# A change to a kernel

A Trainium2 kernel in raw Bass. Each change is traced through the code before it is run; then its result is given, and at the end why.

## The inputs

From the reference program:

~~~python
kernel_name = 'mk_adaln_d1_jaxref_r4_1b4b87'
~~~

The reference program's inputs, by name, type and shape:

~~~text
L0_attn_x: float32 [8, 512, 512]
L0_attn_Wk: float32 [512, 512]
L0_attn_Wv: float32 [512, 512]
L0_attn_Wr: float32 [512, 512]
L0_attn_Wo: float32 [512, 512]
L0_attn_time_decay: float32 [16, 32]
L0_attn_time_first: float32 [16, 32]
L0_ffn_w_gate_up: float32 [4096, 512]
L0_ffn_w_proj: float32 [512, 2048]
L0_c: float32 [8, 512]
L0_wmod: float32 [512, 3072]
~~~

## The kernel

This version passes the check below. Parts that the changes do not touch are left out, as marked.

~~~python
import math
from contextlib import ExitStack
import concourse.bass as bass
from concourse import mybir
F32 = mybir.dt.float32
F32R = mybir.dt.float32r
BF16 = mybir.dt.bfloat16
ALU = mybir.AluOpType
ACT = mybir.ActivationFunctionType
P = 128
B = 8
T = 512
D = 512
HID = 2048
KD = D // P
TT = T // P
GROUP = 64
NJ = HID // P
N_GU = KD * (2 * HID // 512)
N_PIECES = N_GU + NJ
HOLD_A, HOLD_B = 24, 5
PPB = N_PIECES // B
LN_EPS = 1e-5
DEN_EPS = 1e-6
W_MIN, W_MAX = math.exp(-10.0), math.exp(10.0)
RMS_EPS = 2.0 ** -23
SCALE_MIN = 1.0011717677116394e-08
TERNARY_EDGE = 257.0 / 512.0
SA, CA, GA, SB, CB, GB = range(6)
COL_SA, COL_CA, COL_SB, COL_CB = (4 * n for n in range(4))
def piece_gu(k, h):
    return k * (2 * HID // 512) + h // 512, h % 512
def attn_ffn_block(nc, x, w_attn, pieces, c_t, wmod, decay_in, first_in, out):
    gates_dram = nc.dram_tensor("gates_scratch", (2, B, D), F32, kind="Internal").ap()
    x2_dram = nc.dram_tensor("x2_scratch", (B, T, D), F32, kind="Internal").ap()
    x_v = x.rearrange("b (t p) d -> b p t d", p=P)
    x2_v = x2_dram.rearrange("b (t p) d -> b p t d", p=P)
    out_v = out.rearrange("b (t p) d -> b p t d", p=P)
    w_attn_v = w_attn.rearrange("w (k p) n -> w p k n", p=P)
    wmod_v = wmod.rearrange("(k p) (m n) -> m p k n", p=P, n=D)
    with ExitStack() as ctx:
        def sem(name):
            return ctx.enter_context(nc.semaphore(name))
        def keep(name, shape, dt, stack=ctx):
            return stack.enter_context(nc.sbuf_tensor(name, shape, dt))
        bank = [ctx.enter_context(nc.psum_tensor(f"bank{n}", [P, 512], F32)) for n in range(8)]
        with ExitStack() as early:
            keep("gap0", [P, 12, 512], F32, early)
            gates = keep("gates", [P, 2, 512], F32, early)
            gate_signs = keep("gate_signs", [P, 2, 512], F32, early)
            mod_rows = keep("mod_rows", [P, 4, 512], F32, early)
            keep("gap1", [P, 4, 512], F32, early)
            wmod_sb = keep("wmod_sb", [P, 6, KD, 512], F32, early)
        wq = keep("wq", [P, N_PIECES, 512], F32R)
        xn = keep("xn", [P, TT, D], F32)
        h_t = keep("h_t", [P, KD, T], F32)
        rw = [keep(f"rw{n}", [P, KD, T], F32) for n in range(2)]
        xres = keep("xres", [P, TT, D], F32)
        mod_cols = keep("mod_cols", [P, 16, B], F32)
        ident = keep("ident", [P, P], F32)
        group_mean = keep("group_mean", [P, P], BF16)
        ones = keep("ones", [P, 4], F32)
        minus_half = keep("minus_half", [P, TT], F32)
        decay = keep("decay", [P, KD], F32)
        first = keep("first", [P, KD], F32)
        c_cols = keep("c_cols", [P, KD, B], F32)
        c_silu = keep("c_silu", [P, KD, B], F32)
        ln_st = keep("ln_st", [P, TT, 6], F32)
        ln_mv = keep("ln_mv", [P, 5, TT], F32)
        ln_mean = keep("ln_mean", [P, TT], F32)
        ln_ve = keep("ln_ve", [P, TT], F32)
        rstd = keep("rstd", [P, TT], F32)
        ms = keep("ms", [P, TT], F32)
        inv = keep("inv", [P, TT], F32)
# ... lines 75 to 90 left out
        ga_rows = keep("ga_rows", [P, D], F32, phase1)
# ... lines 92 to 100 left out
        gb_rows = keep("gb_rows", [P, D], F32, phase2)
        phase2.close()
        x2 = [h_t, rw[0]]
        yt2 = xres
        cols_in = sem("cols_in")
        c_in = sem("c_in")
        x0_in = [sem(f"x0_in{t}") for t in range(TT)]
        wmod_chunk_in = [[sem(f"wmod_in{m}_{k}") for k in range(KD)] for m in (SA, CA)]
        wmod_in = {m: sem(f"wmod_in{m}") for m in (SB, CB, GA, GB)}
        wa_in = [sem(f"wa_in{n}") for n in range(4)]
        raw_in = [sem(f"raw_in{n}") for n in range(2)]
        xn_in = sem("xn_in")
        xres_in = sem("xres_in")
        gates_out = sem("gates_out")
        ga_in = sem("ga_in")
        x2_out = sem("x2_out")
        x2_in = sem("x2_in")
        gb_in = sem("gb_in")
        out_out = sem("out_out")
        consts = sem("consts")
        ident_zero = sem("ident_zero")
        mean_zero = sem("mean_zero")
        silu_c = sem("silu_c")
        decay1 = sem("decay1")
        decay_ready = sem("decay_ready")
        mod_filled = sem("mod_filled")
        mod_read = sem("mod_read")
        gate_step = sem("gate_step")
        ln_stats = sem("ln_stats")
        ln_step = sem("ln_step")
        ln_var = sem("ln_var")
        ln_rstd = sem("ln_rstd")
        xn_ready = sem("xn_ready")
        t1_filled = sem("t1_filled")
# ... lines 135 to 147 left out
        y_filled = sem("y_filled")
        y_read = sem("y_read")
# ... lines 150 to 174 left out
        KVR_BANKS = [(0, 1, 2), (4, 5, 6)]
        WO_BANKS = (2, 0, 1, 2)
        WO_BANKS_END = (7, 4, 5, 6)
        T1_BANKS = (4, 5, 6, 7)
        MEAN_BANK = 3
        def batches(eng, one):
            one(0, 0, True, False)
            with eng.Fori(0, B // 2 - 1) as pair:
                one(pair * 2 + 1, 1, False, False)
                one(pair * 2 + 2, 0, False, False)
            one(B - 1, 1, False, True)
        def at(i):
            return bass.ds(i, 1)
        PER_BATCH = NJ + 3
        def slot_chunk(i, j, is_first, is_last):
            before = 1 if (j >= 2 or is_first) else 0
            if not is_last:
                before += (j > 11) + (j > 13)
            return i * PER_BATCH + (1 + j + before)
        def slot_ssq(i):
            return i * PER_BATCH + 3
        def slot_rows(i, half):
            return i * PER_BATCH + (14 if half == 0 else 17)
        SLOT_SSQ_END = B * PER_BATCH + 1 - 2
        block = ctx.enter_context(nc.Block())
        @block.sync
        def _(sp):
            sp.dma_start(c_cols[:], c_t).then_inc(c_in, 16)
            def load_wmod_chunks(m, chunks):
                for k in chunks:
                    sp.dma_start(wmod_sb[:, m, k], wmod_v[m, :, k]).then_inc(wmod_chunk_in[m][k], 16)
            load_wmod_chunks(SA, (0, 1))
            for t in range(TT):
# ... lines 208 to 215 left out
            for q in range(2):
                sp.dma_start(raw[:, q], pieces[q]).then_inc(raw_in[q], 16)
            def rows_of(rows, i):
                return rows[i] if isinstance(i, int) else rows[at(i)].rearrange("a p t d -> p (a t) d")
            def tile_of(rows, i, t):
                return rows[i, :, t] if isinstance(i, int) else rows[at(i), :, t].rearrange("a p d -> p (a d)")
            def gate_of(g, i):
                row = gates_dram[g, i:i + 1, :] if isinstance(i, int) else gates_dram[g, at(i), :]
                return row.broadcast_to([P, D])
            def load_later(n):
                if n < 4:
                    m = (SB, CB, GA, GB)[n]
                    sp.dma_start(wmod_sb[:, m], wmod_v[m]).then_inc(wmod_in[m], 16)
                elif n == 4:
                    sp.dma_start(wa[:, 3], w_attn_v[3]).then_inc(wa_in[3], 16)
                else:
                    sp.dma_start(xres[:], x_v[0]).then_inc(xres_in, 16)
            def load_pieces(i, is_first, is_last):
                for n in range(PPB):
                    if is_last and n + 2 >= PPB:
                        break
                    sp.wait_ge(sign_ready, i * PPB + n + 1)
                    if isinstance(i, int):
                        src = pieces[i * PPB + n + 2]
                    else:
                        src = pieces[at(i * PPB + (n + 2))].rearrange("a p n -> p (a n)")
                    sp.dma_start(raw[:, n % 2], src).then_inc(raw_in[n % 2], 16)
                    if is_first:
                        load_later(n)
            def store_x2(i):
                for t in range(TT):
                    sp.wait_ge(x2_ready, i * TT + t + 1)
                    sp.dma_start(tile_of(x2_v, i, t), xres[:, t]).then_inc(x2_out, 16)
            def attention(i, parity, is_first, is_last):
                if not is_last:
                    sp.wait_ge(t1_filled, (i + 1) * KD)
                    sp.dma_start(xn[:], rows_of(x_v, i + 1)).then_inc(xn_in, 16)
                load_pieces(i, is_first, is_last)
                if is_first:
                    sp.wait_ge(gate_step, 4)
                    sp.dma_start(gates_dram.rearrange("g b d -> b g d"),
                                 gates[0:B]).then_inc(gates_out, 16)
                    sp.wait_ge(gates_out, 16)
                    sp.dma_start(ga_rows[:], gate_of(0, 0)).then_inc(ga_in, 16)
                    return
                if is_last:
                    sp.wait_ge(y_filled, (B - 1) * TT + 1)
                    sp.dma_start(x2[0][:], x2_v[0]).then_inc(x2_in, 16)
                store_x2(i - 1)
                sp.wait_ge(x2_out, i * TT * 16)
                sp.dma_start(xres[:], rows_of(x_v, i)).then_inc(xres_in, 16)
                sp.wait_ge(y_read, (i + 1) * TT)
                sp.dma_start(ga_rows[:], gate_of(0, i)).then_inc(ga_in, 16)
            batches(sp, attention)
            store_x2(B - 1)
            sp.wait_ge(x2_out, B * TT * 16)
            sp.wait_ge(wq_ready, N_PIECES)
            sp.dma_start(gb_rows[:], gate_of(1, 0)).then_inc(gb_in, 16)
            def store_out(i, parity):
                for t in range(TT):
                    sp.wait_ge(out_ready, i * TT + t + 1)
                    sp.dma_start(tile_of(out_v, i, t), x2[parity][:, t]).then_inc(out_out, 16)
            def ffn(i, parity, is_first, is_last):
                if not is_first:
                    sp.wait_ge(out_read, i * TT)
                    sp.dma_start(gb_rows[:], gate_of(1, i)).then_inc(gb_in, 16)
                    store_out(i - 1, 1 - parity)
                    if not is_last:
                        sp.wait_ge(out_out, i * TT * 16)
                if not is_last:
                    sp.dma_start(x2[1 - parity][:], rows_of(x2_v, i + 1)).then_inc(x2_in, 16)
            batches(sp, ffn)
            store_out(B - 1, 1)
            sp.wait_ge(out_out, B * TT * 16)
        @block.tensor
        def _(pe):
            def modulation(m, into, filled):
                if m not in (SA, CA):
                    pe.wait_ge(wmod_in[m], 16)
                for k in range(KD):
                    if m in (SA, CA):
                        pe.wait_ge(wmod_chunk_in[m][k], 16)
                    mm = nc.tensor.matmul(bank[into][0:B, :], c_silu[:, k, :], wmod_sb[:, m, k, :],
                                          start=(k == 0), stop=(k == KD - 1))
                mm.then_inc(filled, 1)
            def mod_columns(row, into):
                for c in range(2 * KD):
                    mm = nc.tensor.transpose(bank[into][:, c * B:(c + 1) * B],
                                             mod_rows[0:B, row + c // KD, (c % KD) * P:(c % KD + 1) * P],
                                             ident[0:B, 0:B])
                mm.then_inc(mod_filled, 1)
            def transpose_rows(k, into):
                for t in range(TT):
                    mm = nc.tensor.transpose(bank[into][:, t * P:(t + 1) * P], xn[:, t, k * P:(k + 1) * P], ident[:])
                return mm
            def rows_1(chunks=range(KD)):
                for k in chunks:
                    transpose_rows(k, T1_BANKS[k]).then_inc(t1_filled, 1)
            def mean_of_groups(i, n):
                pe.wait_ge(abs_ready, i * PPB + n + 1)
                if not (isinstance(i, int) and i == 0 and n == 0):
                    pe.wait_ge(mean_read, i * PPB + n)
                nc.tensor.matmul(bank[MEAN_BANK][:], group_mean[:], q_abs[:, n % 2, :],
                                 start=True, stop=True).then_inc(mean_filled, 1)
            def project_out(i, parity, t, banks=WO_BANKS):
                for k in range(KD):
                    mm = nc.tensor.matmul(bank[banks[t]][:], rw[parity][:, k, t * P:(t + 1) * P], wa[:, 3, k, :],
                                          start=(k == 0), stop=(k == KD - 1))
                mm.then_inc(y_filled, 1)
            def attention(i, parity, is_first, is_last):
                for c in range(KD):
# ... lines 327 to 329 left out
                    for w in range(3):
                        if is_first and c == 0 and w == 0:
                            pe.wait_ge(mod_read, 3)
                        if is_first and c == 0:
                            pe.wait_ge(wa_in[w], 16)
                        if c == 0 and not is_first:
                            pe.wait_ge(y_read, (i - 1) * TT + w + 2)
                        for k in range(KD):
                            if c == 0 and w == 0:
                                pe.wait_ge(ht_ready, i * KD + k + 1)
                            mm = nc.tensor.matmul(bank[KVR_BANKS[c % 2][w]][:], wa[:, w, k, c * P:(c + 1) * P],
                                                  h_t[:, k, :], start=(k == 0), stop=(k == KD - 1))
                        mm.then_inc(kvr_filled, 1)
                        tile = 3 * c + w
                        if tile % 2 == 1:
                            mean_of_groups(i, tile // 2)
                pe.wait_ge(kv_read, i * KD + 3)
                pe.wait_ge(er_ready, i * KD + 3)
                if is_first:
                    modulation(SB, WO_BANKS[0], y_filled)
                    modulation(CB, WO_BANKS[1], y_filled)
                    modulation(GA, WO_BANKS[2], y_filled)
                    pe.wait_ge(y_read, 2)
                    pe.wait_ge(mean_read, PPB)
                    mod_columns(2, MEAN_BANK)
                    pe.wait_ge(kv_read, (i + 1) * KD)
                    pe.wait_ge(er_ready, (i + 1) * KD)
                    pe.wait_ge(xn_ready, (i + 2) * TT)
                    rows_1()
                    pe.wait_ge(y_read, 1)
                    modulation(GB, WO_BANKS[3], y_filled)
                    pe.wait_ge(mod_read, 4)
                    pe.wait_ge(wa_in[3], 16)
                    return
                pe.wait_ge(rw_ready, i * KD)
                if is_last:
                    project_out(i - 1, 1 - parity, 0, WO_BANKS_END)
                    pe.wait_ge(kv_read, (i + 1) * KD)
# ... lines 368 to 377 left out
                project_out(i - 1, 1 - parity, 2)
                pe.wait_ge(y_read, i * TT + 1)
                project_out(i - 1, 1 - parity, 3)
            def hold_clock(count):
                for _ in range(count):
                    nc.tensor.matmul(bank[MEAN_BANK][:, 0:P], group_mean[:], group_mean[:], start=True, stop=True)
            pe.wait_ge(consts, 5)
            hold_clock(HOLD_A)
            pe.wait_ge(silu_c, 1)
            modulation(SA, 0, mod_filled)
            modulation(CA, 1, mod_filled)
            pe.wait_ge(xn_ready, TT)
            rows_1((0, 1))
            pe.wait_ge(mod_read, 2)
            mod_columns(0, 2)
            rows_1((2, 3))
# ... lines 394 to 438 left out
            def ffn(i, parity, is_first, is_last):
                if is_first:
                    pe.wait_ge(wq_ready, N_PIECES)
                pe.wait_ge(pair_read, 2 if is_first else slot_rows(i - 1, 1) + 1)
                for j in range(NJ):
                    s = slot_chunk(i, j, is_first, is_last)
                    sp_ = (parity + slot_chunk(0, j, is_first, is_last)) % 2
                    up(s, sp_, parity, j)
                    if j >= 2:
                        if j == 2 and is_first:
                            pe.wait_ge(y_read, (B + 1) * TT)
                        if j == 2 and not is_first:
                            pe.wait_ge(out_read, i * TT)
                        down(i, j - 2)
                    elif not is_first:
                        down(i - 1, NJ - 2 + j)
                    if j == 1 and not is_first:
                        sum_squares(i - 1, slot_ssq(i), (parity + 3) % 2, 1 - parity)
                    if not is_last and j in (11, 13):
                        half = (j - 11) // 2
                        if half == 0:
                            pe.wait_ge(xn_ready, (B + 2 + i) * TT)
                        wait_pair(slot_rows(i, half))
                        rows_2(slot_rows(i, half), (parity + (14, 17)[half]) % 2, half)
# ... lines 463 to 482 left out
        def _(act):
            def modulate(b, k):
                act.wait_ge(t1_filled, b * KD + k + 1)
                nc.scalar.activation(h_t[:, k, :], bank[T1_BANKS[k]][:], ACT.Identity,
                                     scale=mod_col(COL_CA + k, b), bias=mod_col(COL_SA + k, b)
                                     ).then_inc(ht_ready, 1)
            def abs_and_sign(i, n):
                act.wait_ge(raw_in[n % 2], (i * (PPB // 2) + n // 2 + 1) * 16)
                if not (isinstance(i, int) and i == 0 and n < 2):
                    act.wait_ge(wq_ready, i * PPB + n - 1)
                nc.scalar.activation(q_abs[:, n % 2, :], raw[:, n % 2, :], ACT.Abs).then_inc(abs_ready, 1)
                nc.scalar.activation(q_sign[:, n % 2, :], raw[:, n % 2, :], ACT.Sign).then_inc(sign_ready, 1)
            act.wait_ge(c_in, 16)
            nc.scalar.activation(c_silu[:], c_cols[:], ACT.Silu).then_inc(silu_c, 1)
            act.wait_ge(cols_in, 32)
            nc.scalar.activation(decay[:], decay[:], ACT.Exp).then_inc(decay1, 1)
            nc.scalar.activation(first[:], first[:], ACT.Exp).then_inc(decay_ready, 1)
            act.wait_ge(decay1, 1)
            nc.scalar.activation(decay[:], decay[:], ACT.Exp, scale=-1.0).then_inc(decay_ready, 1)
            act.wait_ge(mod_read, 3)
            for k in range(KD):
                modulate(0, k)
            abs_and_sign(0, 0)
            def attention(i, parity, is_first, is_last):
                for c in range(KD):
                    for w in range(3):
                        if w == 0:
                            act.wait_ge(kvr_filled, i * 12 + 3 * c + 1)
                            if not (is_first and c < 2):
                                act.wait_ge(kv_read, i * KD + c - 1)
                            nc.scalar.activation(kw[:, c % 2, :], bank[KVR_BANKS[c % 2][0]][:],
                                                 ACT.Exp).then_inc(exp_ready, 1)
                        if w == 2:
                            act.wait_ge(kvr_filled, i * 12 + 3 * c + 3)
                            if not (is_first and c < 2):
                                act.wait_ge(prod_done, i * KD + c - 1)
                            nc.scalar.activation(er[:, c % 2, :], bank[KVR_BANKS[c % 2][2]][:], ACT.Exp,
                                                 scale=-1.0).then_inc(er_ready, 1)
                        tile = 3 * c + w
                        if tile % 2 == 1:
                            n = tile // 2
                            act.wait_ge(mean_filled, i * PPB + n + 1)
                            if not (is_first and n == 0):
                                act.wait_ge(scale_ready, i * PPB + n)
                            nc.scalar.activation(q_mean[:], bank[MEAN_BANK][:], ACT.Copy).then_inc(mean_read, 1)
                            if n + 1 < PPB:
                                abs_and_sign(i, n + 1)
                            elif not is_last:
                                abs_and_sign(i + 1, 0)
                if not is_last:
                    for k in range(KD):
                        modulate(i + 1, k)
# ... lines 535 to 543 left out
            def ffn(i, parity, is_first, is_last):
                for j in range(NJ):
                    s = slot_chunk(i, j, is_first, is_last)
                    sp_ = (parity + slot_chunk(0, j, is_first, is_last)) % 2
                    act.wait_ge(pair_filled, s + 1)
                    nc.scalar.activation(sg[:, j % 2, :], bank[2 * sp_][:], ACT.Silu).then_inc(silu_ready, 1)
                    act.wait_ge(pair_read, s + 1)
                    wait_hid_used(act, i, j, is_first)
                    nc.scalar.activation(hid_s[:, j % 2, 0, :], hid[:, j % 2, :], ACT.Copy).then_inc(hi_ready, 1)
                    if j == 0:
                        nc.scalar.activation(ssq[:, parity, :], hid[:, 0, :], ACT.Square).then_inc(sq_ready, 1)
                    else:
                        if j == 1 and not is_first:
                            act.wait_ge(ssq_ready, i * (NJ - 1))
                        if j >= 3:
                            act.wait_ge(ssq_ready, i * (NJ - 1) + j - 2)
                        nc.scalar.activation(hid_sq[:, j % 2, :], hid[:, j % 2, :], ACT.Square).then_inc(sq_ready, 1)
                    if not is_last and j in (11, 13):
                        rows_hi(i + 1, (j - 11) // 2, 1 - parity)
            batches(act, ffn)
        @block.vector
        def _(dve):
            nc.vector.memset(minus_half[:], -0.5).then_inc(consts, 1)
            nc.vector.memset(ones[:], 1.0).then_inc(consts, 1)
            nc.vector.memset(group_mean[:], 0.0).then_inc(mean_zero, 1)
            dve.wait_ge(mean_zero, 1)
            nc.vector.memset(group_mean[0:GROUP, 0:GROUP], 1.0 / GROUP).then_inc(consts, 1)
            nc.vector.memset(group_mean[GROUP:P, GROUP:P], 1.0 / GROUP).then_inc(consts, 1)
            def take_part(row, into, filled, count, read):
                dve.wait_ge(filled, count)
                nc.vector.tensor_scalar(mod_rows[0:B, row, :], bank[into][0:B, :], float(row % 2), None,
                                        ALU.add).then_inc(read, 1)
            def take_columns(col, into, count):
                dve.wait_ge(mod_filled, count)
                nc.vector.tensor_copy(mod_cols[:, col:col + 2 * KD, :].rearrange("p c b -> p (c b)"),
                                      bank[into][:, 0:2 * KD * B]).then_inc(mod_read, 1)
            def stats(b, rows):
                for t in range(TT):
                    if isinstance(b, int) and b == 0:
                        dve.wait_ge(x0_in[t], 16)
                    nc.vector.bn_stats(ln_st[:, t, :], rows[:, t, :]).then_inc(ln_stats, 1)
                mean_e, m2_e, mean_o, m2_o = (ln_st[:, :, n] for n in (1, 2, 4, 5))
                dve.wait_ge(ln_stats, (b + 1) * TT)
                nc.vector.tensor_tensor(ln_mv[:, 0, :], mean_e, mean_o, ALU.add).then_inc(ln_step, 1)
                nc.vector.tensor_tensor(ln_mv[:, 1, :], mean_e, mean_o, ALU.subtract).then_inc(ln_step, 1)
                nc.vector.tensor_tensor(ln_mv[:, 2, :], m2_e, m2_o, ALU.add).then_inc(ln_step, 1)
                dve.wait_ge(ln_step, b * 6 + 3)
                nc.vector.tensor_scalar(ln_mean[:], ln_mv[:, 0, :], 0.5, None, ALU.mult).then_inc(ln_step, 1)
                nc.vector.scalar_tensor_tensor(out=ln_mv[:, 3, :], in0=ln_mv[:, 1, :], scalar=0.25,
                                               in1=ln_mv[:, 1, :], op0=ALU.mult, op1=ALU.mult).then_inc(ln_step, 1)
                nc.vector.tensor_scalar(ln_mv[:, 4, :], ln_mv[:, 2, :], 1.0 / D, LN_EPS,
                                        ALU.mult, ALU.add).then_inc(ln_step, 1)
                dve.wait_ge(ln_step, b * 6 + 6)
                nc.vector.tensor_tensor(ln_ve[:], ln_mv[:, 3, :], ln_mv[:, 4, :], ALU.add).then_inc(ln_var, 1)
            def normalize(b, rows):
                dve.wait_ge(ln_rstd, b + 1)
                for t in range(TT):
                    nc.vector.tensor_scalar(xn[:, t, :], rows[:, t, :], ln_mean[:, t:t + 1], rstd[:, t:t + 1],
                                            ALU.subtract, ALU.mult).then_inc(xn_ready, 1)
            stats(0, xn)
            normalize(0, xn)
            take_part(0, 0, mod_filled, 1, mod_read)
            take_part(1, 1, mod_filled, 2, mod_read)
            take_columns(COL_SA, 2, 3)
            dve.wait_ge(decay_ready, 2)
            def clip(i, c):
                dve.wait_ge(exp_ready, i * KD + c + 1)
                nc.vector.tensor_scalar(kw[:, c % 2, :], kw[:, c % 2, :], W_MIN, W_MAX,
                                        ALU.max, ALU.min).then_inc(clip_done, 1)
            def recur(i, c):
                n = i * KD + c + 1
                dve.wait_ge(clip_done, n)
                nc.vector.tensor_tensor(kw[:, c % 2, 0:1], kw[:, c % 2, 0:1], first[:, c:c + 1],
                                        ALU.mult).then_inc(first_done, 1)
                dve.wait_ge(first_done, n)
                nc.vector.tensor_tensor_scan(den[:], decay[:, c:c + 1].to_broadcast([P, T]), kw[:, c % 2, :], 0.0,
                                             ALU.mult, ALU.add).then_inc(den_done, 1)
                dve.wait_ge(kvr_filled, i * 12 + 3 * c + 2)
                nc.vector.tensor_tensor(wv[:], bank[KVR_BANKS[c % 2][1]][:], kw[:, c % 2, :],
                                        ALU.mult).then_inc(kv_read, 1)
                dve.wait_ge(den_done, n)
                nc.vector.tensor_scalar(den[:], den[:], DEN_EPS, None, ALU.add).then_inc(den_eps, 1)
                dve.wait_ge(kv_read, n)
                nc.vector.tensor_tensor_scan(num[:], decay[:, c:c + 1].to_broadcast([P, T]), wv[:], 0.0,
                                             ALU.mult, ALU.add).then_inc(num_done, 1)
            def finish(i, c, parity):
                n = i * KD + c + 1
                dve.wait_ge(er_ready, n)
                dve.wait_ge(den_eps, n)
                nc.vector.scalar_tensor_tensor(out=prod[:], in0=er[:, c % 2, :], scalar=1.0, in1=den[:],
                                               op0=ALU.add, op1=ALU.mult).then_inc(prod_done, 1)
                dve.wait_ge(prod_done, n)
                nc.vector.reciprocal(prod[:], prod[:]).then_inc(rec_done, 1)
                dve.wait_ge(rec_done, n)
                dve.wait_ge(num_done, n)
                nc.vector.tensor_tensor(rw[parity][:, c, :], num[:], prod[:], ALU.mult).then_inc(rw_ready, 1)
            def quantize_abs(i, n, is_first):
                q = i * PPB + n
                a, s, value = q_abs[:, n % 2, :], q_scale[:, n % 2, :], q_val[:, n % 2, :]
                dve.wait_ge(mean_read, q + 1)
                if not (is_first and n < 2):
                    dve.wait_ge(wq_ready, q - 1)
                nc.vector.tensor_scalar(s, q_mean[:], SCALE_MIN, None, ALU.max).then_inc(scale_ready, 1)
                dve.wait_ge(scale_ready, q + 1)
                dve.wait_ge(abs_ready, q + 1)
                nc.vector.tensor_tensor(value, s, a, ALU.subtract).then_inc(rest_ready, 1)
                nc.vector.scalar_tensor_tensor(out=q_mask[:, n % 2, :], in0=s, scalar=TERNARY_EDGE, in1=a,
                                               op0=ALU.mult, op1=ALU.is_lt).then_inc(mask_ready, 1)
                dve.wait_ge(rest_ready, q + 1)
                nc.vector.tensor_tensor(value, a, value, ALU.add).then_inc(value_ready, 1)
            def take_y(i, banks=WO_BANKS, tiles=range(TT)):
                dve.wait_ge(ga_in, (i + 1) * 16)
                for t in tiles:
                    dve.wait_ge(y_filled, (i + 1) * TT + t + 1)
                    if t > 0 or isinstance(i, int) and i > 0:
                        dve.wait_ge(x2_ready, i * TT + t)
                    nc.vector.tensor_tensor(yt1[:], bank[banks[t]][:], ga_rows[:], ALU.mult).then_inc(y_read, 1)
            def attention(i, parity, is_first, is_last):
                for c in range(KD):
                    for w in range(3):
                        if w == 0:
                            if c > 0:
                                finish(i, c - 1, parity)
                            clip(i, c)
                        if w == 1:
                            recur(i, c)
                        tile = 3 * c + w
                        if tile % 2 == 1:
                            quantize_abs(i, tile // 2, is_first)
                        if w == 1 and c == 1 and not is_last:
                            dve.wait_ge(xn_in, (i + 1) * 16)
                            stats(i + 1, xn)
                        if w == 1 and c == 2 and not is_last:
                            normalize(i + 1, xn)
                finish(i, KD - 1, parity)
                if is_first:
                    take_part(2, WO_BANKS[0], y_filled, 1, y_read)
                    take_part(3, WO_BANKS[1], y_filled, 2, y_read)
                    for g in range(2):
                        dve.wait_ge(y_filled, g + 3)
                        nc.vector.tensor_copy(gates[0:B, g, :], bank[WO_BANKS[g + 2]][0:B, :]).then_inc(y_read, 1)
                        if g == 0:
                            take_columns(COL_SB, MEAN_BANK, 4)
                    gate, sign = gates[0:B], gate_signs[0:B]
                    dve.wait_ge(y_read, 4)
                    nc.vector.tensor_scalar(sign, gate, 0.0, 2.0, ALU.is_ge, ALU.mult).then_inc(gate_step, 1)
                    dve.wait_ge(gate_step, 1)
                    nc.vector.tensor_scalar(sign, sign, -1.0, None, ALU.add).then_inc(gate_step, 1)
                    dve.wait_ge(gate_step, 2)
                    nc.vector.tensor_tensor(gate, gate, sign, ALU.mult).then_inc(gate_step, 1)
                    dve.wait_ge(gate_step, 3)
                    nc.vector.scalar_tensor_tensor(out=gate, in0=gate, scalar=0.25, in1=sign,
                                                   op0=ALU.max, op1=ALU.mult).then_inc(gate_step, 1)
                elif not is_last:
                    take_y(i - 1)
            batches(dve, attention)
            take_y(B - 2, WO_BANKS_END, (0,))
            dve.wait_ge(x2_in, 16)
            stats(B, x2[0])
            normalize(B, x2[0])
            take_y(B - 2, WO_BANKS_END, (1, 2, 3))
            def rows_lo(b, half, s, sp_, parity):
# ... lines 706 to 708 left out
                for n in range(2):
                    k = 2 * half + n
                    nc.vector.tensor_scalar(h2f[:, n, :], bank[2 * sp_ + n][:], mod_col(COL_CB + k, b),
                                            mod_col(COL_SB + k, b), ALU.mult, ALU.add).then_inc(h2f_ready, 1)
                for n in range(2):
                    k = 2 * half + n
# ... lines 715 to 737 left out
            def ffn(i, parity, is_first, is_last):
                for j in range(NJ):
                    g = i * NJ + j
                    s = slot_chunk(i, j, is_first, is_last)
                    sp_ = (parity + slot_chunk(0, j, is_first, is_last)) % 2
                    dve.wait_ge(silu_ready, g + 1)
                    if not (is_first and j < 2):
                        dve.wait_ge(sq_ready, g - 1)
                    nc.vector.tensor_tensor(hid[:, j % 2, :], bank[2 * sp_ + 1][:], sg[:, j % 2, :],
                                            ALU.mult).then_inc(pair_read, 1)
                    dve.wait_ge(hi_ready, g + 1)
                    wait_hid_used(dve, i, j, is_first)
                    nc.vector.tensor_tensor(hid_s[:, j % 2, 1, :], hid[:, j % 2, :],
                                            hid_s[:, j % 2, 0, :].bitcast(F32), ALU.subtract).then_inc(lo_ready, 1)
                    if is_first and j < 2:
                        take_y(B - 1, WO_BANKS_END, (2 + j,))
                    if j == 1 and not is_first:
                        take_out(i - 1)
                        mean_square(slot_ssq(i), (parity + 3) % 2)
                    if j == 2 and not is_first:
                        add_residual(i - 1, 1 - parity)
                    if not is_last and j == 8:
                        dve.wait_ge(x2_in, (i + 2) * 16)
                        stats(i + (B + 1), x2[1 - parity])
                    if not is_last and j == 9:
                        normalize(i + (B + 1), x2[1 - parity])
                    if not is_last and j in (11, 13):
                        half = (j - 11) // 2
                        rows_lo(i + 1, half, slot_rows(i, half), (parity + (14, 17)[half]) % 2, 1 - parity)
# ... lines 767 to 799 left out
            def attention(i, parity, is_first, is_last):
                for n in range(PPB):
                    quantize(i, n)
                    if n == 1 and not is_last:
                        root(i + 1)
                if is_last:
                    root(B)
                if not is_first:
                    add_x(i - 1)
# ... lines 809 to 813 left out
            def ffn(i, parity, is_first, is_last):
                for j in range(1, NJ):
                    if j == 2 and not is_first:
                        inverse_rms(i - 1, slot_ssq(i))
                    pool.wait_ge(sq_ready, i * NJ + j + 1)
                    if j > 1:
                        pool.wait_ge(ssq_ready, i * (NJ - 1) + j - 1)
                    nc.gpsimd.tensor_tensor(ssq[:, parity, :], ssq[:, parity, :], hid_sq[:, j % 2, :],
                                            ALU.add).then_inc(ssq_ready, 1)
                    if j == 9 and not is_last:
                        root(i + (B + 1))
            batches(pool, ffn)
            inverse_rms(B - 1, SLOT_SSQ_END)
def kernel(L0_attn_x, L0_attn_Wk, L0_attn_Wv, L0_attn_Wr, L0_attn_Wo, L0_attn_time_decay, L0_attn_time_first,
# ... lines 828 to 845 left out
    args = [nc.dram_tensor(n, a.shape, mybir.dt.from_np(a.dtype), kind="ExternalInput").ap() for n, a in arrays.items()]
    out = nc.dram_tensor("out", (B, T, D), F32, kind="ExternalOutput").ap()
# ... lines 848 to 851 left out
~~~

## The check

Each version is built for the chip and then run in the instruction-level simulator with its race detector on. The run must end, and the outputs must be finite and agree with the reference within bounds. A version can fail by a data race, a semaphore race, a deadlock, NaN or inf, wrong values, a read of memory that it has not written, or a refusal by the build. The simulator fills memory that was never written with NaN and refuses most reads of bytes that still belong to an earlier tile. The race detector takes semaphore waits and drains, with what follows from them, as order. Queue order serves between TensorE's matmuls and transposes, except in the row-tile case below; on another engine it does not order a compute instruction's write after an earlier compute instruction's read, whatever the distance. It also counts as data races, when nothing orders them, two engines on one PSUM bank and 32-partition quadrant, reads included; two matmuls from different row tiles of one tiling mode into one bank and quadrant; and two Pool instructions in which different Q7 cores both read or both write the same 16 partitions, the cores being counted from each operand's start partition. A wait on an engine's compute instruction covers its earlier compute instructions. Most reads of SBUF or PSUM bytes last written under another tensor's name are refused, padding included.

## Change 1, to the kernel above

~~~diff
--- before.py
+++ after.py
@@ -27,11 +27,13 @@
 SCALE_MIN = 1.0011717677116394e-08
 TERNARY_EDGE = 257.0 / 512.0
 SA, CA, GA, SB, CB, GB = range(6)
+SPLIT_PARTS = (GA, GB, SB, CB)
 COL_SA, COL_CA, COL_SB, COL_CB = (4 * n for n in range(4))
 def piece_gu(k, h):
     return k * (2 * HID // 512) + h // 512, h % 512
 def attn_ffn_block(nc, x, w_attn, pieces, c_t, wmod, decay_in, first_in, out):
-    gates_dram = nc.dram_tensor("gates_scratch", (2, B, D), F32, kind="Internal").ap()
+    gates_dram = nc.dram_tensor("gates_scratch", (2 * KD * B, P), F32, kind="Internal").ap()
+    gates_v = gates_dram.rearrange("(g k b) f -> g b k f", g=2, k=KD)
     x2_dram = nc.dram_tensor("x2_scratch", (B, T, D), F32, kind="Internal").ap()
     x_v = x.rearrange("b (t p) d -> b p t d", p=P)
     x2_v = x2_dram.rearrange("b (t p) d -> b p t d", p=P)
@@ -45,12 +47,14 @@
             return stack.enter_context(nc.sbuf_tensor(name, shape, dt))
         bank = [ctx.enter_context(nc.psum_tensor(f"bank{n}", [P, 512], F32)) for n in range(8)]
         with ExitStack() as early:
-            keep("gap0", [P, 12, 512], F32, early)
-            gates = keep("gates", [P, 2, 512], F32, early)
-            gate_signs = keep("gate_signs", [P, 2, 512], F32, early)
+            keep("batch0_pieces", [P, PPB, 512], F32, early)
+            wmod_hi = keep("wmod_hi", [P, 3, KD, 512], F32R, early)
             mod_rows = keep("mod_rows", [P, 4, 512], F32, early)
-            keep("gap1", [P, 4, 512], F32, early)
+            keep("gap", [P, 2, 512], F32, early)
             wmod_sb = keep("wmod_sb", [P, 6, KD, 512], F32, early)
+        with ExitStack() as early:
+            keep("before_wmod", [P, N_PIECES // 2, 512], F32, early)
+            wmod_lo = keep("wmod_lo", [P, 6, KD, 512], F32R, early)
         wq = keep("wq", [P, N_PIECES, 512], F32R)
         xn = keep("xn", [P, TT, D], F32)
         h_t = keep("h_t", [P, KD, T], F32)
@@ -65,6 +69,10 @@
         first = keep("first", [P, KD], F32)
         c_cols = keep("c_cols", [P, KD, B], F32)
         c_silu = keep("c_silu", [P, KD, B], F32)
+        c_split = keep("c_split", [P, KD, 2 * B], F32R)
+        gate_cols = keep("gate_cols", [P, 2 * KD, B], F32)
+        gate_signs = keep("gate_signs", [P, 2 * KD, B], F32)
+        gate_rows = keep("gate_rows", [2 * KD * B, P], F32)
         ln_st = keep("ln_st", [P, TT, 6], F32)
         ln_mv = keep("ln_mv", [P, 5, TT], F32)
         ln_mean = keep("ln_mean", [P, TT], F32)
@@ -106,7 +114,7 @@
         c_in = sem("c_in")
         x0_in = [sem(f"x0_in{t}") for t in range(TT)]
         wmod_chunk_in = [[sem(f"wmod_in{m}_{k}") for k in range(KD)] for m in (SA, CA)]
-        wmod_in = {m: sem(f"wmod_in{m}") for m in (SB, CB, GA, GB)}
+        wmod_in = {m: sem(f"wmod_in{m}") for m in SPLIT_PARTS}
         wa_in = [sem(f"wa_in{n}") for n in range(4)]
         raw_in = [sem(f"raw_in{n}") for n in range(2)]
         xn_in = sem("xn_in")
@@ -121,10 +129,15 @@
         ident_zero = sem("ident_zero")
         mean_zero = sem("mean_zero")
         silu_c = sem("silu_c")
+        c_hi = sem("c_hi")
+        c_lo = sem("c_lo")
+        wmod_hi_ready = sem("wmod_hi_ready")
+        wmod_lo_ready = sem("wmod_lo_ready")
         decay1 = sem("decay1")
         decay_ready = sem("decay_ready")
         mod_filled = sem("mod_filled")
         mod_read = sem("mod_read")
+        join_step = sem("join_step")
         gate_step = sem("gate_step")
         ln_stats = sem("ln_stats")
         ln_step = sem("ln_step")
@@ -183,6 +196,8 @@
                 one(pair * 2 + 1, 1, False, False)
                 one(pair * 2 + 2, 0, False, False)
             one(B - 1, 1, False, True)
+        SPLIT_HI_AT = ((1, 1), (2, 1), (3, 0), (3, 1))
+        SPLIT_LO_AT = ((1, 2), (2, 2), (3, 1), (3, 2))
         def at(i):
             return bass.ds(i, 1)
         PER_BATCH = NJ + 3
@@ -220,11 +235,13 @@
             def tile_of(rows, i, t):
                 return rows[i, :, t] if isinstance(i, int) else rows[at(i), :, t].rearrange("a p d -> p (a d)")
             def gate_of(g, i):
-                row = gates_dram[g, i:i + 1, :] if isinstance(i, int) else gates_dram[g, at(i), :]
-                return row.broadcast_to([P, D])
+                row = gates_v[g, i:i + 1] if isinstance(i, int) else gates_v[g, at(i)]
+                return row.broadcast_to([P, KD, P])
+            def by_chunk(rows):
+                return rows[:].rearrange("p (k f) -> p k f", k=KD)
             def load_later(n):
                 if n < 4:
-                    m = (SB, CB, GA, GB)[n]
+                    m = SPLIT_PARTS[n]
                     sp.dma_start(wmod_sb[:, m], wmod_v[m]).then_inc(wmod_in[m], 16)
                 elif n == 4:
                     sp.dma_start(wa[:, 3], w_attn_v[3]).then_inc(wa_in[3], 16)
@@ -252,11 +269,10 @@
                     sp.dma_start(xn[:], rows_of(x_v, i + 1)).then_inc(xn_in, 16)
                 load_pieces(i, is_first, is_last)
                 if is_first:
-                    sp.wait_ge(gate_step, 4)
-                    sp.dma_start(gates_dram.rearrange("g b d -> b g d"),
-                                 gates[0:B]).then_inc(gates_out, 16)
+                    sp.wait_ge(mod_read, 6)
+                    sp.dma_start(gates_dram, gate_rows[:]).then_inc(gates_out, 16)
                     sp.wait_ge(gates_out, 16)
-                    sp.dma_start(ga_rows[:], gate_of(0, 0)).then_inc(ga_in, 16)
+                    sp.dma_start(by_chunk(ga_rows), gate_of(0, 0)).then_inc(ga_in, 16)
                     return
                 if is_last:
                     sp.wait_ge(y_filled, (B - 1) * TT + 1)
@@ -265,12 +281,12 @@
                 sp.wait_ge(x2_out, i * TT * 16)
                 sp.dma_start(xres[:], rows_of(x_v, i)).then_inc(xres_in, 16)
                 sp.wait_ge(y_read, (i + 1) * TT)
-                sp.dma_start(ga_rows[:], gate_of(0, i)).then_inc(ga_in, 16)
+                sp.dma_start(by_chunk(ga_rows), gate_of(0, i)).then_inc(ga_in, 16)
             batches(sp, attention)
             store_x2(B - 1)
             sp.wait_ge(x2_out, B * TT * 16)
             sp.wait_ge(wq_ready, N_PIECES)
-            sp.dma_start(gb_rows[:], gate_of(1, 0)).then_inc(gb_in, 16)
+            sp.dma_start(by_chunk(gb_rows), gate_of(1, 0)).then_inc(gb_in, 16)
             def store_out(i, parity):
                 for t in range(TT):
                     sp.wait_ge(out_ready, i * TT + t + 1)
@@ -278,7 +294,7 @@
             def ffn(i, parity, is_first, is_last):
                 if not is_first:
                     sp.wait_ge(out_read, i * TT)
-                    sp.dma_start(gb_rows[:], gate_of(1, i)).then_inc(gb_in, 16)
+                    sp.dma_start(by_chunk(gb_rows), gate_of(1, i)).then_inc(gb_in, 16)
                     store_out(i - 1, 1 - parity)
                     if not is_last:
                         sp.wait_ge(out_out, i * TT * 16)
@@ -290,14 +306,26 @@
         @block.tensor
         def _(pe):
             def modulation(m, into, filled):
-                if m not in (SA, CA):
-                    pe.wait_ge(wmod_in[m], 16)
                 for k in range(KD):
-                    if m in (SA, CA):
-                        pe.wait_ge(wmod_chunk_in[m][k], 16)
+                    pe.wait_ge(wmod_chunk_in[m][k], 16)
                     mm = nc.tensor.matmul(bank[into][0:B, :], c_silu[:, k, :], wmod_sb[:, m, k, :],
                                           start=(k == 0), stop=(k == KD - 1))
                 mm.then_inc(filled, 1)
+            def modulation_split(n, into):
+                m = SPLIT_PARTS[n]
+                pe.wait_ge(wmod_hi_ready, n + 1)
+                pe.wait_ge(wmod_lo_ready, n + 1)
+                for k in range(KD):
+                    for part, w in enumerate((wmod_hi[:, n % 3, k, :], wmod_lo[:, m, k, :])):
+                        mm = nc.tensor.matmul(bank[into][0:2 * B, :], c_split[:, k, :], w,
+                                              start=(k == 0 and part == 0), stop=(k == KD - 1 and part == 1))
+                mm.then_inc(y_filled, 1)
+            def split_columns(row, into):
+                for c in range(2 * KD):
+                    mm = nc.tensor.transpose(bank[into][:, c * 2 * B:(c + 1) * 2 * B],
+                                             mod_rows[0:2 * B, row + c // KD, (c % KD) * P:(c % KD + 1) * P],
+                                             ident[0:2 * B, 0:2 * B])
+                mm.then_inc(mod_filled, 1)
             def mod_columns(row, into):
                 for c in range(2 * KD):
                     mm = nc.tensor.transpose(bank[into][:, c * B:(c + 1) * B],
@@ -343,22 +371,29 @@
                         tile = 3 * c + w
                         if tile % 2 == 1:
                             mean_of_groups(i, tile // 2)
+                        if is_first and (c, w) == (2, 0):
+                            modulation_split(0, 7)
+                        if is_first and (c, w) == (3, 0):
+                            pe.wait_ge(y_read, 1)
+                            modulation_split(1, 7)
                 pe.wait_ge(kv_read, i * KD + 3)
                 pe.wait_ge(er_ready, i * KD + 3)
                 if is_first:
-                    modulation(SB, WO_BANKS[0], y_filled)
-                    modulation(CB, WO_BANKS[1], y_filled)
-                    modulation(GA, WO_BANKS[2], y_filled)
+                    modulation_split(2, 2)
+                    modulation_split(3, 0)
                     pe.wait_ge(y_read, 2)
                     pe.wait_ge(mean_read, PPB)
-                    mod_columns(2, MEAN_BANK)
+                    split_columns(0, MEAN_BANK)
                     pe.wait_ge(kv_read, (i + 1) * KD)
                     pe.wait_ge(er_ready, (i + 1) * KD)
                     pe.wait_ge(xn_ready, (i + 2) * TT)
                     rows_1()
-                    pe.wait_ge(y_read, 1)
-                    modulation(GB, WO_BANKS[3], y_filled)
-                    pe.wait_ge(mod_read, 4)
+                    pe.wait_ge(y_read, 4)
+                    split_columns(2, 1)
+                    pe.wait_ge(gate_step, 5)
+                    nc.tensor.transpose(bank[2][0:2 * KD * B, 0:P],
+                                        gate_cols[:].rearrange("p c b -> p (c b)"), ident[:]).then_inc(mod_filled, 1)
+                    pe.wait_ge(mod_read, 6)
                     pe.wait_ge(wa_in[3], 16)
                     return
                 pe.wait_ge(rw_ready, i * KD)
@@ -384,6 +419,7 @@
             pe.wait_ge(consts, 5)
             hold_clock(HOLD_A)
             pe.wait_ge(silu_c, 1)
+            pe.wait_ge(c_lo, 1)
             modulation(SA, 0, mod_filled)
             modulation(CA, 1, mod_filled)
             pe.wait_ge(xn_ready, TT)
@@ -494,6 +530,8 @@
                 nc.scalar.activation(q_sign[:, n % 2, :], raw[:, n % 2, :], ACT.Sign).then_inc(sign_ready, 1)
             act.wait_ge(c_in, 16)
             nc.scalar.activation(c_silu[:], c_cols[:], ACT.Silu).then_inc(silu_c, 1)
+            act.wait_ge(silu_c, 1)
+            nc.scalar.activation(c_split[:, :, 0:B], c_silu[:], ACT.Copy).then_inc(c_hi, 1)
             act.wait_ge(cols_in, 32)
             nc.scalar.activation(decay[:], decay[:], ACT.Exp).then_inc(decay1, 1)
             nc.scalar.activation(first[:], first[:], ACT.Exp).then_inc(decay_ready, 1)
@@ -503,9 +541,17 @@
             for k in range(KD):
                 modulate(0, k)
             abs_and_sign(0, 0)
+            def split_hi(n):
+                act.wait_ge(wmod_in[SPLIT_PARTS[n]], 16)
+                if n == 3:
+                    act.wait_ge(y_filled, 1)
+                nc.scalar.activation(wmod_hi[:, n % 3], wmod_sb[:, SPLIT_PARTS[n]],
+                                     ACT.Copy).then_inc(wmod_hi_ready, 1)
             def attention(i, parity, is_first, is_last):
                 for c in range(KD):
                     for w in range(3):
+                        if is_first and (c, w) in SPLIT_HI_AT:
+                            split_hi(SPLIT_HI_AT.index((c, w)))
                         if w == 0:
                             act.wait_ge(kvr_filled, i * 12 + 3 * c + 1)
                             if not (is_first and c < 2):
@@ -569,10 +615,24 @@
             dve.wait_ge(mean_zero, 1)
             nc.vector.memset(group_mean[0:GROUP, 0:GROUP], 1.0 / GROUP).then_inc(consts, 1)
             nc.vector.memset(group_mean[GROUP:P, GROUP:P], 1.0 / GROUP).then_inc(consts, 1)
-            def take_part(row, into, filled, count, read):
-                dve.wait_ge(filled, count)
+            def take_part(row, into, count):
+                dve.wait_ge(mod_filled, count)
                 nc.vector.tensor_scalar(mod_rows[0:B, row, :], bank[into][0:B, :], float(row % 2), None,
-                                        ALU.add).then_inc(read, 1)
+                                        ALU.add).then_inc(mod_read, 1)
+            def split_lo(n):
+                m = SPLIT_PARTS[n]
+                dve.wait_ge(wmod_hi_ready, n + 1)
+                nc.vector.tensor_tensor(wmod_lo[:, m], wmod_sb[:, m], wmod_hi[:, n % 3].bitcast(F32),
+                                        ALU.subtract).then_inc(wmod_lo_ready, 1)
+            def take_split(n, into):
+                dve.wait_ge(y_filled, n + 1)
+                nc.vector.tensor_copy(mod_rows[0:2 * B, n, :], bank[into][0:2 * B, :]).then_inc(y_read, 1)
+            def join(out, into, count, done):
+                dve.wait_ge(mod_filled, count)
+                cols = bank[into][:, 0:4 * KD * B].rearrange("p (c s b) -> p s c b", s=2, b=B)
+                nc.vector.tensor_copy(out, cols[:, 1]).then_inc(join_step, 1)
+                dve.wait_ge(join_step, count - 3)
+                nc.vector.tensor_tensor(out, cols[:, 0], out, ALU.add).then_inc(done, 1)
             def take_columns(col, into, count):
                 dve.wait_ge(mod_filled, count)
                 nc.vector.tensor_copy(mod_cols[:, col:col + 2 * KD, :].rearrange("p c b -> p (c b)"),
@@ -600,10 +660,13 @@
                 for t in range(TT):
                     nc.vector.tensor_scalar(xn[:, t, :], rows[:, t, :], ln_mean[:, t:t + 1], rstd[:, t:t + 1],
                                             ALU.subtract, ALU.mult).then_inc(xn_ready, 1)
+            dve.wait_ge(c_hi, 1)
+            nc.vector.tensor_tensor(c_split[:, :, B:2 * B], c_silu[:], c_split[:, :, 0:B].bitcast(F32),
+                                    ALU.subtract).then_inc(c_lo, 1)
             stats(0, xn)
             normalize(0, xn)
-            take_part(0, 0, mod_filled, 1, mod_read)
-            take_part(1, 1, mod_filled, 2, mod_read)
+            take_part(0, 0, 1)
+            take_part(1, 1, 2)
             take_columns(COL_SA, 2, 3)
             dve.wait_ge(decay_ready, 2)
             def clip(i, c):
@@ -670,31 +733,40 @@
                         tile = 3 * c + w
                         if tile % 2 == 1:
                             quantize_abs(i, tile // 2, is_first)
+                        if is_first and (c, w) in SPLIT_LO_AT:
+                            split_lo(SPLIT_LO_AT.index((c, w)))
+                        if is_first and (c, w) in ((2, 2), (3, 2)):
+                            take_split(c - 2, 7)
                         if w == 1 and c == 1 and not is_last:
                             dve.wait_ge(xn_in, (i + 1) * 16)
                             stats(i + 1, xn)
                         if w == 1 and c == 2 and not is_last:
                             normalize(i + 1, xn)
+                if is_first:
+                    take_split(2, 2)
+                    take_split(3, 0)
+                    join(gate_cols[:], MEAN_BANK, 4, gate_step)
+                    gate, sign = gate_cols[:], gate_signs[:]
+                    dve.wait_ge(gate_step, 1)
+                    nc.vector.tensor_scalar(sign, gate, 0.0, 2.0, ALU.is_ge, ALU.mult).then_inc(gate_step, 1)
+                    dve.wait_ge(gate_step, 2)
+                    nc.vector.tensor_scalar(sign, sign, -1.0, None, ALU.add).then_inc(gate_step, 1)
+                    dve.wait_ge(gate_step, 3)
+                    nc.vector.tensor_tensor(gate, gate, sign, ALU.mult).then_inc(gate_step, 1)
+                    dve.wait_ge(gate_step, 4)
+                    nc.vector.scalar_tensor_tensor(out=gate, in0=gate, scalar=0.25, in1=sign,
+                                                   op0=ALU.max, op1=ALU.mult).then_inc(gate_step, 1)
+                    join(mod_cols[:, COL_SB:COL_SB + 2 * KD, :], 1, 5, mod_read)
+                    dve.wait_ge(mod_read, 4)
+                    scales = mod_cols[:, COL_CB:COL_CB + KD, :]
+                    nc.vector.tensor_scalar(scales, scales, 1.0, None, ALU.add).then_inc(mod_read, 1)
+                    dve.wait_ge(mod_filled, 6)
+                    nc.vector.tensor_copy(gate_rows[:], bank[2][0:2 * KD * B, 0:P]
+                                          ).then_inc(mod_read, 1)
                 finish(i, KD - 1, parity)
                 if is_first:
-                    take_part(2, WO_BANKS[0], y_filled, 1, y_read)
-                    take_part(3, WO_BANKS[1], y_filled, 2, y_read)
-                    for g in range(2):
-                        dve.wait_ge(y_filled, g + 3)
-                        nc.vector.tensor_copy(gates[0:B, g, :], bank[WO_BANKS[g + 2]][0:B, :]).then_inc(y_read, 1)
-                        if g == 0:
-                            take_columns(COL_SB, MEAN_BANK, 4)
-                    gate, sign = gates[0:B], gate_signs[0:B]
-                    dve.wait_ge(y_read, 4)
-                    nc.vector.tensor_scalar(sign, gate, 0.0, 2.0, ALU.is_ge, ALU.mult).then_inc(gate_step, 1)
-                    dve.wait_ge(gate_step, 1)
-                    nc.vector.tensor_scalar(sign, sign, -1.0, None, ALU.add).then_inc(gate_step, 1)
-                    dve.wait_ge(gate_step, 2)
-                    nc.vector.tensor_tensor(gate, gate, sign, ALU.mult).then_inc(gate_step, 1)
-                    dve.wait_ge(gate_step, 3)
-                    nc.vector.scalar_tensor_tensor(out=gate, in0=gate, scalar=0.25, in1=sign,
-                                                   op0=ALU.max, op1=ALU.mult).then_inc(gate_step, 1)
-                elif not is_last:
+                    return
+                if not is_last:
                     take_y(i - 1)
             batches(dve, attention)
             take_y(B - 2, WO_BANKS_END, (0,))
~~~

### Trace

1. Hunks, in order.
- `SPLIT_PARTS = (GA, GB, SB, CB)` = (2, 5, 3, 4); `gates_dram` becomes [64, 128], viewed `(g k b) f`.
- Early SBUF: `batch0_pieces`, `wmod_hi` (F32R), `mod_rows`, `gap`, `wmod_sb`; a second early stack puts `wmod_lo` (F32R) behind `before_wmod`. New `c_split`, `gate_cols`, `gate_signs`, `gate_rows`.
- New semaphores `c_hi`, `c_lo`, `wmod_hi_ready`, `wmod_lo_ready`, `join_step`; `SPLIT_HI_AT`, `SPLIT_LO_AT`.
- SP: 3-D gate broadcast, new load order, gate store after `mod_read` 6.
- PE: `modulation_split` into banks 7, 7, 2, 0; `split_columns` into banks 3, 1; transpose into bank 2; wait on `c_lo`.
- ACT: `c_split` high half, `split_hi`.
- DVE: `c_split` low half, `split_lo`, `take_split`, `join`, gate block moved ahead of `finish(i, KD - 1, parity)`.

2. Layout in rows of 2 KiB. N_GU = 4·8 = 32, N_PIECES = 48, PPB = 6. First stack: rows 0-5 pad, `wmod_hi` 6-17, `mod_rows` 18-21, `gap` 22-23, `wmod_sb` 24-47. Second stack: 24 rows of pad, `wmod_lo` 24-47. So `wmod_lo[:, m]` covers the same bytes as `wmod_sb[:, m]`, and both lie under `wq` rows 24-47. The new kept tensors add 256 + 256 + 256 + 512 bytes; the total cannot be formed (lines 75 to 100 left out).

3. Does the aliasing give a read under the wrong name? `split_hi(n)` reads `wmod_sb[:, m]` after `wmod_in[m]` 16. `split_lo(n)` waits `wmod_hi_ready` n + 1, reads `wmod_sb[:, m]` and writes `wmod_lo[:, m]` element for element in one instruction. PE then reads `wmod_lo[:, m, k, :]` after `wmod_lo_ready` n + 1, the name last written. `modulation` reads only m = 0, 1 under `wmod_sb`, rows 24-31, which no split touches. Batch 0 quantizes pieces 0-5 into rows 0-5; `quantize` is left out. Rows 6 onward are written in batch 1, behind PE's `pe.wait_ge(mod_read, 6)` through `mean_filled`. Names agree at each printed read.

4. Slot reuse in `wmod_hi`: n = 3 takes slot 0. `act.wait_ge(y_filled, 1)` covers the matmuls of split 0, which themselves waited `wmod_lo_ready` 1, so DVE's read of slot 0 is covered too.

5. Can the loads arrive in time without a cycle? `load_later(n)` follows `sp.wait_ge(sign_ready, n + 1)`. ACT's signs: 1 before attention, 2 at (0,1), 3 at (1,0), 4 at (1,2). `split_hi(0)` at (1,1) needs sign 1; `split_hi(1)` at (2,1) sign 2; `split_hi(2)` at (3,0) sign 3; `split_hi(3)` at (3,1) sign 4. Each sign precedes its split on ACT.

6. Main loop of batch 0. PE at the end of (2,0) waits hi 1 and lo 1. DVE's `split_lo(0)` at (1,2) follows `quantize_abs` n = 2, needing `mean_read` 3 from PE's mean at (1,2): already issued. DVE `take_split(0, 7)` at (2,2) waits `y_filled` 1 and gives `y_read` 1. PE at (3,0) issues mean 4, waits `y_read` 1, hi 2, lo 2; ACT (2,1) and DVE (2,2) need nothing from PE past (2,1). Bank 7 was last read by `modulate(0, 3)`, covered by `ht_ready` 4 at c = 0, w = 0. DVE (3,1) `split_lo(2)`, (3,2) `split_lo(3)` and `take_split(1, 7)` give `y_read` 2. No cycle here.

7. Banks 2 and 0 after the loop: `kv_read` 3 and `er_ready` 3 cover the c = 2 readers of banks 1, 2; ACT's `er` follows its bank 0 read, and a wait covers that engine's earlier instructions. Splits 2 and 3 bring `y_filled` to 4, DVE's takes bring `y_read` to 4, as later batches expect.

8. Tail of batch 0 on PE: `split_columns(0, MEAN_BANK)` gives `mod_filled` 4 after `y_read` 2 and `mean_read` 6; then `kv_read` 4, `er_ready` 4, `xn_ready` 8. `kv_read` 4 comes from `recur(0, 3)` at (3,1), `er_ready` 4 from ACT (3,2), `xn_ready` 8 from `normalize(1, xn)` at (2,1). None depends on the deferred `finish`. `rows_1()` writes bank 7 after `y_read` 2. `split_columns(2, 1)` gives `mod_filled` 5 after `y_read` 4. `gate_step` runs: join 1, then 2, 3, 4, 5. The transpose into bank 2 waits 5 and gives `mod_filled` 6; bank 2's reader is covered by `y_read` 4. `mod_read`: 3 before, join 4, scales 5, `gate_rows` copy 6. `join_step` waits are count − 3 = 1 and 2, matching two copies. All waits can be met.

9. Overwrite of `mod_rows` rows 0, 1: earlier readers are the `mod_columns(0, 2)` transposes, covered by `take_columns` waiting `mod_filled` 3 on DVE. Closed by that wait.

10. The removed block and `finish(0, 3)` moved later. It reads `er[:, 1]`, `den`, `num`, writes `prod`, `rw[0][:, 3]`. ACT's next write of `er[:, 1]` waits `prod_done` 4+1−1 = 4, which this `finish` gives. PE reads `rw` after `rw_ready` i·KD. `den` and `num` are rewritten only later on DVE, after `clip(1, 0)`, with the same instruction sequence between as before. Banks 0, 1, 2, 3 in batch 1 are written after `mod_read` 6, which covers all earlier DVE reads.

11. `gate_rows` store: `sp.wait_ge(mod_read, 6)`, then `gates_out` 16 before the broadcast. `mod_read` has only DVE as a source; `y_filled` only PE.

12. Values. `c_split` holds hi in columns 0:8, lo in 8:16; the output [16, 512] holds c_hi·W in partitions 0-7 and c_lo·W in 8-15, with W = hi + lo accumulated in one group, `start` only on k = 0, part 0. The transposes place chunk c at columns c·16, layout (c s b), 128 columns; `join` adds s = 0 and s = 1. Rows 0, 1 give GA, GB as c = g·4 + k; the transpose gives rows (g k b), matching `gates_v`. Rows 2, 3 give SB, CB at columns 8-15 of `mod_cols`; `scales` adds 1 to 12-15, replacing `float(row % 2)`.

13. Operands. `join` takes one PSUM input and starts at partition 0. F32R outputs from ACT and DVE with F32R matmul operands: the Trainium skill, page "PSUM — Partial Sum Buffer", mentions float32r matmuls with M below 128 clearing only written quadrants, so M = 16 clears quadrant 0, the one written. No DMA has an F32R destination, so no cast is asked of SP. The broadcast DMA has 128 outermost and 512-byte runs. Whether the build accepts an in-place write under a second name with another dtype, the Trainium skill does not say; this stays a residual risk.

14. Weighing. No printed wait forms a cycle, counts match, and each reuse has a covering wait. The riskiest new access is the in-place `wmod_lo[:, m]` write over `wmod_sb[:, m]`, ordered after ACT's read by `dve.wait_ge(wmod_hi_ready, n + 1)` and before PE's read by `pe.wait_ge(wmod_lo_ready, n + 1)`. Remaining risks are a build refusal over F32R or space. The version is expected to pass.

Verdict before the run: it passes the check (chance of passing: 72 in 100).

### Result

The version passed the check.

## Why change 1 passed

A near version failed with a data race:

~~~text
PsumBankConflict: PSUM bank conflict (core 0): PE WRITE(bank3) and the earlier DVE READ(bank3) both use PSUM bank 3, partitions 0-31, and nothing orders them: the earlier instruction is DVE instruction #105 and engine PE is only synchronized with DVE instructions through #104.
Prior Instruction I-4490 : DVE TensorCopy wait:S[mod_filled]>=4 out=[dt.float32@gate_cols_set:[[64, 128], [1, 64]]] in=[dt.float32@bank3_set+8:[[512, 128], [16, 8], [1, 8]]]  update:S[join_step]++1
[cut]
~~~

From that version to this one (the hunks that bear on the fault; one other is left out):

~~~diff
--- before.py
+++ after.py
@@ -199,5 +199,4 @@
         SPLIT_HI_AT = ((1, 1), (2, 1), (3, 0), (3, 1))
         SPLIT_LO_AT = ((1, 2), (2, 2), (3, 1), (3, 2))
-        GATE_COL, SHIFT_COL, TURN_COL = (n * 2 * KD * 2 * B for n in range(3))
         def at(i):
             return bass.ds(i, 1)
@@ -322,8 +321,7 @@
                                               start=(k == 0 and part == 0), stop=(k == KD - 1 and part == 1))
                 mm.then_inc(y_filled, 1)
-            def split_columns(row, col):
+            def split_columns(row, into):
                 for c in range(2 * KD):
-                    at_col = col + c * 2 * B
-                    mm = nc.tensor.transpose(bank[MEAN_BANK][:, at_col:at_col + 2 * B],
+                    mm = nc.tensor.transpose(bank[into][:, c * 2 * B:(c + 1) * 2 * B],
                                              mod_rows[0:2 * B, row + c // KD, (c % KD) * P:(c % KD + 1) * P],
                                              ident[0:2 * B, 0:2 * B])
@@ -392,7 +390,7 @@
                     rows_1()
                     pe.wait_ge(y_read, 4)
-                    split_columns(2, SHIFT_COL)
+                    split_columns(2, 1)
                     pe.wait_ge(gate_step, 5)
-                    nc.tensor.transpose(bank[MEAN_BANK][0:2 * KD * B, TURN_COL:TURN_COL + P],
+                    nc.tensor.transpose(bank[2][0:2 * KD * B, 0:P],
                                         gate_cols[:].rearrange("p c b -> p (c b)"), ident[:]).then_inc(mod_filled, 1)
                     pe.wait_ge(mod_read, 6)
@@ -630,7 +628,7 @@
                 dve.wait_ge(y_filled, n + 1)
                 nc.vector.tensor_copy(mod_rows[0:2 * B, n, :], bank[into][0:2 * B, :]).then_inc(y_read, 1)
-            def join(out, col, count, done):
+            def join(out, into, count, done):
                 dve.wait_ge(mod_filled, count)
-                cols = bank[MEAN_BANK][:, col:col + 4 * KD * B].rearrange("p (c s b) -> p s c b", s=2, b=B)
+                cols = bank[into][:, 0:4 * KD * B].rearrange("p (c s b) -> p s c b", s=2, b=B)
                 nc.vector.tensor_copy(out, cols[:, 1]).then_inc(join_step, 1)
                 dve.wait_ge(join_step, count - 3)
@@ -748,5 +746,5 @@
                     take_split(2, 2)
                     take_split(3, 0)
-                    join(gate_cols[:], GATE_COL, 4, gate_step)
+                    join(gate_cols[:], MEAN_BANK, 4, gate_step)
                     gate, sign = gate_cols[:], gate_signs[:]
                     dve.wait_ge(gate_step, 1)
@@ -759,10 +757,10 @@
                     nc.vector.scalar_tensor_tensor(out=gate, in0=gate, scalar=0.25, in1=sign,
                                                    op0=ALU.max, op1=ALU.mult).then_inc(gate_step, 1)
-                    join(mod_cols[:, COL_SB:COL_SB + 2 * KD, :], SHIFT_COL, 5, mod_read)
+                    join(mod_cols[:, COL_SB:COL_SB + 2 * KD, :], 1, 5, mod_read)
                     dve.wait_ge(mod_read, 4)
                     scales = mod_cols[:, COL_CB:COL_CB + KD, :]
                     nc.vector.tensor_scalar(scales, scales, 1.0, None, ALU.add).then_inc(mod_read, 1)
                     dve.wait_ge(mod_filled, 6)
-                    nc.vector.tensor_copy(gate_rows[:], bank[MEAN_BANK][0:2 * KD * B, TURN_COL:TURN_COL + P]
+                    nc.vector.tensor_copy(gate_rows[:], bank[2][0:2 * KD * B, 0:P]
                                           ).then_inc(mod_read, 1)
                 finish(i, KD - 1, parity)
~~~

The tightest place is the tail of batch 0, where PE keeps transposing while DVE reads earlier transposes. In the near version every result went to `bank[MEAN_BANK]`, at columns 0, 128 and 256. The message names the reader: the `tensor_copy` in `join` that waits on `mod_filled` 4 and writes `gate_cols`, DVE #105. PE was synchronized through #104 only, which fits `pe.wait_ge(y_read, 4)` met by `take_split(3, 0)`, the instruction just before that copy. The writer is cut from the message; it is likely the first transpose of `split_columns(2, SHIFT_COL)`.

The message states the rule: two engines on one bank and quadrant need an order. The Trainium skill, page "PSUM — Partial Sum Buffer", agrees that disjoint columns of one bank and quadrant still collide.

Here `split_columns(2, 1)` writes bank 1, whose last reader, the `wv` product of `recur(0, 2)`, is covered by `pe.wait_ge(kv_read, i * KD + 3)`. The gate transpose writes `bank[2]`, last read by `take_split(2, 2)` and covered by `y_read` 4. PE next writes bank 3 after `pe.wait_ge(mod_read, 6)`. A run on the chip: not run.

The trace in hindsight. Steps 7, 8 and 10 decided it by covering the last readers of banks 1, 2 and 3. Step 14 ranked the `wmod_lo` write riskiest; the near run points at the bank choice of `split_columns(2, 1)`.

Step 10 is false in "the same instruction sequence between as before": the `take_part` and gate block formerly stood between `finish(0, 3)` and `clip(1, 0)`, and now does not. `dve.wait_ge(clip_done, n)` in `recur` orders the rewrite of `den` and `num`.

Step 3's rows for `wq` rested on the left-out `quantize`. The result settles the doubts of steps 2 and 13 for the build and simulator: the space suffices, and the F32R operands and in-place write are accepted.

To carry over. When a change adds PE transposes whose results DVE reads while PE continues, check each PE write against every DVE read of the same bank and quadrant, whatever the columns: either a wait covers that read, or the write goes to another bank whose last reader is covered.
